# A change to a kernel

A Trainium2 kernel in raw Bass. Each change is traced through the code before it is run; then its result is given, and at the end why.

## The inputs

From the reference program:

~~~python
kernel_name = 'mk_seq_postln_d1_jaxref_r8_7a7bdb'
~~~

The reference program's inputs, by name, type and shape:

~~~text
L0_attn_x: float32 [4, 1024, 128]
L0_attn_time_decay: float32 [128]
L0_attn_time_first: float32 [128]
L0_attn_time_mix_k: float32 [1, 1, 128]
L0_attn_time_mix_v: float32 [1, 1, 128]
L0_attn_time_mix_r: float32 [1, 1, 128]
L0_attn_W_key: float32 [128, 128]
L0_attn_W_value: float32 [128, 128]
L0_attn_W_receptance: float32 [128, 128]
L0_attn_W_output: float32 [128, 128]
L0_ffn_centroids: float32 [8, 128]
L0_ffn_routing_bias: float32 [8]
L0_ffn_Wfc_r: float32 [8, 512, 128]
L0_ffn_Wproj_r: float32 [8, 128, 512]
L0_ffn_Wfc_sh: float32 [2, 512, 128]
L0_ffn_Wproj_sh: float32 [2, 128, 512]
~~~

## The kernel

This version passes the check below. Parts that the changes do not touch are left out, as marked.

~~~python
from contextlib import ExitStack
import numpy as np
import concourse.bass as bass
from concourse import mybir
ALU = mybir.AluOpType
ACT = mybir.ActivationFunctionType
AX_X = mybir.AxisListType.X
F32 = mybir.dt.float32
F16 = mybir.dt.float16
I32 = mybir.dt.int32
U32 = mybir.dt.uint32
P = 128
B, T, C = 4, 1024, 128
TOKENS = B * T
CH = 512
TILES = CH // P
CHUNKS = TOKENS // CH
HALVES = T // CH
NT = TOKENS // P
E = 8
NS = 2
TOP_K = 2
FF = 512
FC = FF // P
SF = NS * FC
UT = 256
UH = UT // P
CAP = TOKENS + UT
ROW = 2 * C + 2
DUMP = E * CAP
UNITS = (TOP_K * TOKENS + E * (UT - 1)) // UT
RING = 4
BODY = 2 * RING
assert (UNITS + 1) % BODY == 0
EXPERT_BITS = E.bit_length() - 1
EPS = 1e-5
RSQRT_LINKS = 8
SW = 64.0
SX = 64.0
SH = 16.0
K_ID, K_I8, K_EB, K_EN, K_IU, K_END = np.cumsum([0, P, TILES * E, E, E, UNITS]).tolist()
class Chunk:
    def __init__(self, half, par):
        self.half, self.par, self.n = half, par, half * 2 + par
class Unit:
    def __init__(self, g, j):
        self.g, self.j = g, j
        self.n = g * BODY + (j - 1)
        self.buf = (j - 1) % RING
        self.turn = g * (BODY // RING) + (j - 1) // RING
        self.first = isinstance(g, int) and self.n < RING
    def back(self, k):
        return Unit(self.g, self.j - k)
FIRST_UNITS = [Unit(0, j) for j in range(1, BODY)]
LAST_UNIT = Unit((UNITS + 1) // BODY - 1, BODY - 1)
PASSES = (UNITS + 1) // BODY
LAST0, LAST1 = (Chunk(CHUNKS // 2 - 1, i) for i in range(2))
def build(nc, xT, w_att, vecs, w_sh, w_rt, cent, bias, kf, kh, kid, out):
    ctx = ExitStack()
    with ctx:
        def sb(name, shape, dt=F32):
            return ctx.enter_context(nc.sbuf_tensor(name, shape, dt))
        def sem(name):
            return ctx.enter_context(nc.semaphore(name))
        sorted_x = nc.dram_tensor("sorted_x", (DUMP + UT, ROW), F16, kind="Internal").ap()
        routed_y = nc.dram_tensor("routed_y", (TOKENS * TOP_K, C), F32, kind="Internal").ap()
# ... lines 67 to 73 left out
        before = half_consts[:, P:2 * P]
# ... lines 75 to 89 left out
        xt = [sb(f"xt{i}", [P, CH + 1]) for i in range(2)]
        state = [sb(f"state{i}", [P, 3, CH + 1]) for i in range(2)]
        diff = sb("diff", [P, 2, CH])
        relu = sb("relu", [P, 2, 2, CH])
        expd = sb("expd", [P, 2, 2, CH])
# ... lines 95 to 177 left out
        ps = ctx.enter_context(nc.psum_tensor("ps", [P, 8, 512], F32))
        K, V, R, ATT = (ps[:, i, :] for i in range(4))
        HID = [hid[i // 2][:, i % 2 * CH:(i % 2 + 1) * CH] for i in range(4)]
        TR = ps[:, 4, :].bitcast(F16).rearrange("p (s n) -> p s n", s=2)
        FCB = [ps[:, 5 + i, :] for i in range(2)]
        Y = ps[:, 7, :]
        LOGIT = ps[:, 3, 0:TILES * E]
        RANK = ps[:, 2, 64:64 + TILES * E]
        TOTAL = ps[:, 2, 128:128 + E]
        FCU = [ps[:, 2 * i:2 * i + 2, :].rearrange("p b n -> p (b n)") for i in range(2)]
        TRU = [ps[:, 4 + i, 0:UT].bitcast(F16).rearrange("p (s n) -> p s n", s=2) for i in range(2)]
        YU = [ps[:, 6 + i, 0:UH * C] for i in range(2)]
# ... lines 190 to 203 left out
        carried = sem("carried")
        sums_carried = sem("sums_carried")
        o_done, p_done, q_done = sem("o_done"), sem("p_done"), sem("q_done")
        diff_done = sem("diff_done")
        relu_done = sem("relu_done")
        first_relu = sem("first_relu")
        exp_state = sem("exp_state")
        exp_out = sem("exp_out")
# ... lines 212 to 215 left out
        aq_done = sem("aq_done")
# ... lines 217 to 293 left out
        def _(sp):
            def load_chunk(c):
                first = isinstance(c.half, int) and c.half == 0
                if not first:
                    sp.wait_ge(att_ready, c.n - 1)
                src = xT[:, bass.ds(c.half, 1), c.par * CH:c.par * CH + CH + 1]
                sp.dma_start(xt[c.par][:, :], src.rearrange("p a n -> p (a n)")).then_inc(xt_in[c.par], 16)
                if not first:
                    sp.wait_ge(w_low, c.n - 1)
                sp.dma_start(stage[c.par][:, :],
                             w_rt[bass.ds(c.n, 1), :, :].rearrange("a p n -> (a p) n")).then_inc(stage_in[c.par], 16)
# ... lines 305 to 324 left out
            def load_unit(u):
                r = sp.value_load(unit_row[0:1, bass.ds(u.n, 1)], min_val=0, max_val=DUMP)
                if not u.first:
                    sp.wait_ge(u_turned, u.n - RING + 1)
                    sp.wait_ge(u_ids, u.n - RING + 1)
                sp.dma_start(xs[u.buf][:, :, :],
                             sorted_x[bass.ds(r, UT), :].rearrange("(j p) w -> p j w", p=P)).then_inc(xs_in[u.buf], 16)
# ... lines 332 to 344 left out
            for n in range(CHUNKS):
                if n < CHUNKS - 2:
                    sp.wait_ge(fin_done, (n + 1) * TILES)
                elif n == CHUNKS - 2:
                    sp.wait_ge(fin_done, (n + 1) * TILES - 1)
                    sp.wait_ge(fin_last, 1)
# ... lines 351 to 356 left out
        def _(pe):
            def mix_x(c, i, bank, ready):
                nc.tensor.matmul(bank, att_w[:, i, 0, :], xt[c.par][:, 1:CH + 1], start=True, stop=False)
                nc.tensor.matmul(bank, att_w[:, i, 1, :], xt[c.par][:, 0:CH], start=False, stop=True).then_inc(ready, 1)
            def turn(c):
                pe.wait_ge(rows_done, c.n * 2 + 2)
                for s in range(2):
                    for t in range(TILES):
                        mm = nc.tensor.transpose(TR[:, s, t * P:(t + 1) * P], rows[c.par][:, t, s * C:(s + 1) * C], ident_h)
                mm.then_inc(turned, 1)
            def route(c):
                pe.wait_ge(x1t_done, c.n + 1)
                for t in range(TILES):
                    for i, (s, w) in enumerate(((0, 0), (0, 1), (1, 0))):
                        mm = nc.tensor.matmul(LOGIT[:, t * E:(t + 1) * E], x1t[c.par][:, s, t * P:(t + 1) * P], cent_w[:, w, :],
                                              start=(t == 0 and i == 0), stop=(i == 2), skip_group_check=True)
                mm.then_inc(logit_ready, 1)
            def rank(c):
                pe.wait_ge(chosen_done, c.n + 1)
                for t in range(TILES):
                    for s in range(t + 1):
                        nc.tensor.matmul(RANK[:, t * E:(t + 1) * E], before if s == t else ones_h, chosen[:, s * E:(s + 1) * E],
                                         start=(t == 0), stop=(s == t), skip_group_check=True)
                for s in range(TILES):
                    mm = nc.tensor.matmul(TOTAL, ones_h, chosen[:, s * E:(s + 1) * E], start=False, stop=(s == TILES - 1),
                                          skip_group_check=True)
                mm.then_inc(rank_ready, 1)
            def shared_fc(c, f):
                n = c.n * SF + f
                if not (isinstance(n, int) and n < 2):
                    pe.wait_ge(hid_done, n - 1)
                for i, (w, s) in enumerate(((0, 0), (0, 1), (1, 0))):
                    mm = nc.tensor.matmul(FCB[f % 2], sh_w[:, w, f * P:(f + 1) * P], x1t[c.par][:, s, :],
                                          start=(i == 0), stop=(i == 2))
                mm.then_inc(fc_ready, 1)
            def shared_proj(c, f):
                if f == 0 and not (isinstance(c.n, int) and c.n == 0):
                    pe.wait_ge(base_done, c.n)
                pe.wait_ge(hid_done, c.n * SF + f + 1)
                for t in range(TILES):
                    mm = nc.tensor.matmul(Y[:, t * C:(t + 1) * C], HID[f % 4][:, t * P:(t + 1) * P], sh_raw[:, 1, f * P:(f + 1) * P],
                                          start=(f == 0 and t == 0), stop=(f == SF - 1), skip_group_check=True)
                mm.then_inc(proj_done, 1)
            def attend_out(c):
                for t in range(TILES):
                    if t % (TILES // 2) == 0:
                        pe.wait_ge(gated_done, c.n * 2 + t // (TILES // 2) + 1)
                    o = ATT[:, t * P:(t + 1) * P]
                    nc.tensor.matmul(o, gated[:, t * P:(t + 1) * P], att_raw[:, 3, :], start=(t == 0), stop=False, skip_group_check=True)
                    mm = nc.tensor.matmul(o, xt[c.par][:, 1 + t * P:1 + (t + 1) * P], ident, start=False, stop=True,
                                          skip_group_check=True)
                mm.then_inc(att_ready, 1)
# ... lines 409 to 434 left out
            def mix_k(c):
                pe.wait_ge(xt_in[c.par], c.half * 16 + 16)
                if not (isinstance(c.n, int) and c.n == 0):
                    pe.wait_ge(diff_done, c.n * 2)
                mix_x(c, 0, K, k_ready)
# ... lines 440 to 456 left out
            def unit_turn(u):
                pe.wait_ge(xs_in[u.buf], (u.turn + 1) * 16)
                if not (isinstance(u.n, int) and u.n < 2):
                    pe.wait_ge(u_xt, u.n - 1)
                for s in range(2):
                    for k in range(UH):
                        mm = nc.tensor.transpose(TRU[u.buf % 2][:, s, k * P:(k + 1) * P], xs[u.buf][:, k, s * C:(s + 1) * C], ident_h)
                mm.then_inc(u_turned, 1)
            def experts_of(n):
                words = nc.values_load_multi_w_load_instructions(
                    codes[0:1, bass.ds(n, 1), :].rearrange("p a n -> p (a n)"), engines=[mybir.EngineType.PE],
                    min_val=0, max_val=E ** (RING + 1) - 1)[1]
                return [(words[0] >> (EXPERT_BITS * i)) & (E - 1) for i in range(RING + 1)] + \
                       [(words[1] >> (EXPERT_BITS * i)) & (E - 1) for i in range(1, RING + 1)]
            def expert_weights(e, s, layer):
                return rt_w[:, bass.ds(e, 1), s, layer * FF:(layer + 1) * FF].rearrange("p a n -> p (a n)")
            def unit_fc(u, e):
                b = u.buf % 2
                w = [expert_weights(e, s, 0) for s in range(2)]
                pe.wait_ge(u_xt, u.n + 1)
                for f in range(FC):
                    if f % 2 == 0 and not (isinstance(u.n, int) and u.n < 2):
                        pe.wait_ge(u_hid, u.n * 2 - 3 + f // 2)
                    for i, (a, s) in enumerate(((0, 0), (0, 1), (1, 0))):
                        mm = nc.tensor.matmul(FCU[b][:, f * UT:(f + 1) * UT], w[a][:, f * P:(f + 1) * P], x1t[b][:, s, 0:UT],
                                              start=(f % 2 == 0 and i == 0), stop=(i == 2), skip_group_check=True)
                    if f % 2 == 1:
                        mm.then_inc(u_fc, 1)
# ... lines 485 to 504 left out
            unit_turn(FIRST_UNITS[0])
            for n, u in enumerate(FIRST_UNITS[1:], 1):
                unit_turn(u)
                unit_fc(u.back(1), e[n - 1])
                if n > 1:
                    unit_proj(u.back(2), e[n - 2])
            with pe.Fori(1, PASSES) as g:
                e = experts_of(g * BODY - 3)
                for j in range(BODY):
                    u = Unit(g, j)
                    unit_turn(u)
                    unit_fc(u.back(1), e[j + 1])
                    unit_proj(u.back(2), e[j])
            e = experts_of(UNITS - 2)
            unit_fc(LAST_UNIT, e[1])
            unit_proj(LAST_UNIT.back(1), e[0])
            unit_proj(LAST_UNIT, e[1])
        @block.scalar
        def _(act):
            def relus(c, s):
                act.wait_ge(diff_done, c.n * 2 + 2)
                nc.scalar.activation(relu[:, s, :, :], diff[:, :, :], ACT.Relu, scale=1.0 - 2.0 * s).then_inc(relu_done, 1)
            def first_relus(d):
                act.wait_ge(diff_done, d + 1)
                nc.scalar.activation(relu[:, 0, d, :], diff[:, d, :], ACT.Relu).then_inc(first_relu, 1)
                nc.scalar.activation(relu[:, 1, d, :], diff[:, d, :], ACT.Relu, scale=-1.0).then_inc(relu_done, 1)
                act.wait_ge(first_relu, d + 1)
                act.wait_ge(relu_done, d + 1)
            def exps_state():
                nc.scalar.activation(expd[:, :, 0, :], relu[:, :, 0, :], ACT.Exp, scale=-1.0).then_inc(exp_state, 1)
            def exps_out():
                nc.scalar.activation(expd[:, :, 1, :], relu[:, :, 1, :], ACT.Exp, scale=-1.0).then_inc(exp_out, 1)
            def gates(c):
                act.wait_ge(r_ready, c.n + 1)
                nc.scalar.activation(exp_r[:, :], R, ACT.Exp, scale=-1.0).then_inc(gate_done, 1)
            def high_weights(c):
                act.wait_ge(stage_in[c.par], c.half * 16 + 16)
                nc.scalar.activation(rt_w[:, bass.ds(c.n, 1), 0, :].rearrange("p a n -> p (a n)"), stage[c.par][:, :],
                                     ACT.Copy, scale=SW).then_inc(w_high, 1)
            def scaled_weights(c):
                nc.scalar.activation(stage[c.par][:, :], stage[c.par][:, :], ACT.Copy, scale=SW).then_inc(w_scaled, 1)
            def normalise(c):
                act.wait_ge(norm_done, c.n * 2 + 2)
                for t in range(TILES):
                    nc.scalar.activation(x1[c.par][:, t, :], ATT[:, t * P:(t + 1) * P], ACT.Identity,
                                         bias=shift[:, t:t + 1], scale=rstd[:, t:t + 1]).then_inc(x1_done, 1)
            def copy_turned(c):
                act.wait_ge(turned, c.n + 1)
                nc.scalar.activation(x1t[c.par][:, :, :], TR, ACT.Copy).then_inc(x1t_done, 1)
            def squash(c):
                act.wait_ge(logits_done, c.n * 2 + 2)
                nc.scalar.activation(exps_l[:, :, :], logits[:, :, :], ACT.Exp, scale=-1.0).then_inc(expl_done, 1)
            def shared_gelu(c, f):
                n = c.n * SF + f
                act.wait_ge(fc_ready, n + 1)
                if not (isinstance(n, int) and n < 4):
                    act.wait_ge(proj_done, n - 3)
                nc.scalar.activation(HID[f % 4], FCB[f % 2], ACT.Gelu, scale=1.0 / (SW * SX)).then_inc(hid_done, 1)
            def step(c, q, n):
                if q is not None:
                    squash(q)
                    shared_gelu(q, 0)
                    shared_gelu(q, 1)
                if c is not None:
                    high_weights(c)
                if q is not None:
                    shared_gelu(q, 2)
                    shared_gelu(q, 3)
                if c is not None:
                    scaled_weights(c)
                if q is not None:
                    for f in range(4, SF - 2):
                        shared_gelu(q, f)
                for s in range(2):
                    if n is not None:
                        relus(n, s)
                    if q is not None:
                        shared_gelu(q, SF - 2 + s)
                if c is not None:
                    normalise(c)
                if n is not None:
                    act.wait_ge(relu_done, n.n * 2 + 2)
                    exps_state()
                    exps_out()
                if c is not None:
                    copy_turned(c)
                if n is not None:
                    gates(n)
            act.wait_ge(att_in, 32)
            nc.scalar.activation(decay[:, :], vec[:, 0:1], ACT.Exp).then_inc(decay_done, 1)
            first_relus(0)
            exps_state()
            first_relus(1)
            exps_out()
            gates(Chunk(0, 0))
            step(Chunk(0, 0), None, Chunk(0, 1))
            step(Chunk(0, 1), Chunk(0, 0), Chunk(1, 0))
            with act.Fori(1, CHUNKS // 2 - 1) as h:
                step(Chunk(h, 0), Chunk(h - 1, 1), Chunk(h, 1))
                step(Chunk(h, 1), Chunk(h, 0), Chunk(h + 1, 0))
            step(LAST0, Chunk(CHUNKS // 2 - 2, 1), LAST1)
            step(LAST1, LAST0, None)
            step(None, LAST1, None)
            act.wait_ge(gap_done, CHUNKS)
            nc.scalar.activation(gap_e[:, :], gap[:, :], ACT.Exp, scale=-1.0).then_inc(gapt_done, 1)
            def unit_xt(u):
                act.wait_ge(u_turned, u.n + 1)
                if not (isinstance(u.n, int) and u.n < 2):
                    act.wait_ge(u_fc, u.n * 2 - 2)
                nc.scalar.activation(x1t[u.buf % 2][:, :, 0:UT], TRU[u.buf % 2], ACT.Copy).then_inc(u_xt, 1)
            def unit_gelu(u):
                b = u.buf % 2
                for h in range(2):
                    part = slice(h * 2 * UT, (h + 1) * 2 * UT)
                    act.wait_ge(u_fc, u.n * 2 + 1 + h)
                    if not (isinstance(u.n, int) and u.n < 2):
                        act.wait_ge(u_hidl, u.n * 2 - 3 + h)
                    nc.scalar.activation(hid[b][:, part], FCU[b][:, part], ACT.Gelu, scale=1.0 / (SW * SX)).then_inc(u_hid, 1)
            def unit_y(u):
                act.wait_ge(u_y, u.n + 1)
                if not u.first:
                    act.wait_ge(y_out[u.buf], u.turn * (16 * UH))
                nc.scalar.activation(ys[u.buf][:, :, :], YU[u.buf % 2], ACT.Copy, scale=1.0 / (SW * SH)).then_inc(u_ys, 1)
            act.wait_ge(hid_done, CHUNKS * SF)
            act.wait_ge(proj_done, CHUNKS * SF)
            unit_xt(FIRST_UNITS[0])
            for u in FIRST_UNITS[1:]:
                unit_xt(u)
                unit_gelu(u.back(1))
                if u.n > 1:
                    unit_y(u.back(2))
            with act.Fori(1, PASSES) as g:
                for j in range(BODY):
                    u = Unit(g, j)
                    unit_xt(u)
                    unit_gelu(u.back(1))
                    unit_y(u.back(2))
            unit_gelu(LAST_UNIT)
            unit_y(LAST_UNIT.back(1))
            unit_y(LAST_UNIT)
            def roots(n):
                act.wait_ge(f_var, n + 1)
                nc.scalar.activation(root[:, :], var_e[:, :], ACT.Sqrt).then_inc(f_root, 1)
            def finish(n, i):
                act.wait_ge(f_norm, n * 2 + 2)
                k = n * 2 + i
                if k >= 4:
                    act.wait_ge(stored[k % 4], k // 4 * 16)
                for t in range(TILES - 1 if k == CHUNKS - 2 else TILES):
                    j = i * TILES + t
                    nc.scalar.activation(fin[k % 4][:, t, :], total[n][:, j, :], ACT.Identity,
                                         bias=f_shift[n % 2][:, j:j + 1], scale=f_rstd[n % 2][:, j:j + 1]).then_inc(fin_done, 1)
            roots(0)
            for n in range(CHUNKS // 2):
                finish(n, 0)
                if n < CHUNKS // 2 - 1:
                    finish(n, 1)
                    roots(n + 1)
        @block.vector
        def _(dve):
            v = nc.vector
            def per_tile(x):
                return x.rearrange("p (t e) -> p t e", e=E)
            def scan_max(c):
                S = state[c.par]
                if c.par == 1:
                    dve.wait_ge(o_done, c.n)
                    v.tensor_copy(S[:, 0, 0:1], state[0][:, 0, CH:CH + 1]).then_inc(carried, 1)
                    dve.wait_ge(carried, c.half + 1)
                dve.wait_ge(k_ready, c.n + 1)
                v.tensor_tensor_scan(S[:, 0, 1:CH + 1], w_row[:, :], K, S[:, 0, 0:1], ALU.add, ALU.max).then_inc(o_done, 1)
                dve.wait_ge(o_done, c.n + 1)
                v.scalar_tensor_tensor(out=diff[:, 0, :], in0=S[:, 0, 0:CH], scalar=neg_w[:, 0:1], in1=K,
                                       op0=ALU.add, op1=ALU.subtract).then_inc(diff_done, 1)
                v.scalar_tensor_tensor(out=diff[:, 1, :], in0=K, scalar=vec[:, 1:2], in1=S[:, 0, 0:CH],
                                       op0=ALU.add, op1=ALU.subtract).then_inc(diff_done, 1)
            def values_state(c):
                dve.wait_ge(v_ready, c.n + 1)
                dve.wait_ge(exp_state, c.n + 1)
                v.tensor_tensor(b2v[:, :], V, expd[:, 0, 0, :], ALU.mult).then_inc(b2v_done, 1)
            def values_out(c):
                dve.wait_ge(exp_out, c.n + 1)
                v.tensor_tensor(bv[:, :], V, expd[:, 1, 1, :], ALU.mult).then_inc(bv_done, 1)
            def scan_p(c):
                S = state[c.par]
                if c.par == 1:
                    dve.wait_ge(q_done, c.n)
                    v.tensor_copy(S[:, 1:3, 0:1], state[0][:, 1:3, CH:CH + 1]).then_inc(sums_carried, 1)
                    dve.wait_ge(sums_carried, c.half + 1)
                dve.wait_ge(b2v_done, c.n + 1)
                v.tensor_tensor_scan(S[:, 1, 1:CH + 1], expd[:, 1, 0, :], b2v[:, :], S[:, 1, 0:1], ALU.mult, ALU.add).then_inc(p_done, 1)
            def scan_q(c):
                S = state[c.par]
                v.tensor_tensor_scan(S[:, 2, 1:CH + 1], expd[:, 1, 0, :], expd[:, 0, 0, :], S[:, 2, 0:1], ALU.mult, ALU.add).then_inc(q_done, 1)
            def old_part(c):
                dve.wait_ge(q_done, c.n + 1)
                v.tensor_tensor(aq[:, :], state[c.par][:, 2, 0:CH], expd[:, 0, 1, :], ALU.mult).then_inc(aq_done, 1)
            def denominators(c):
                dve.wait_ge(aq_done, c.n + 1)
                v.tensor_tensor(den[:, :], aq[:, :], expd[:, 1, 1, :], ALU.add).then_inc(den_done, 1)
            def join(c):
                dve.wait_ge(gate_done, c.n + 1)
                dve.wait_ge(den_done, c.n + 1)
                v.scalar_tensor_tensor(out=both[:, :], in0=exp_r[:, :], scalar=1.0, in1=den[:, :],
                                       op0=ALU.add, op1=ALU.mult).then_inc(both_done, 1)
            def gated_out(c, q):
                dve.wait_ge(both_done, c.n + 1)
                for i in range(2):
                    half = slice(i * CH // 2, (i + 1) * CH // 2)
                    v.reciprocal(inverse[:, half], both[:, half]).then_inc(inverse_done, 1)
                    if i == 0:
                        dve.wait_ge(num_done, c.n + 1)
                    elif q is not None:
                        choose_max(q)
                    dve.wait_ge(inverse_done, c.n * 2 + i + 1)
                    v.tensor_tensor(gated[:, half], num[:, half], inverse[:, half], ALU.mult).then_inc(gated_done, 1)
            def moments(n, w, eps, bst_s, mv_s, var_s):
                dve.wait_ge(bst_s, n * w + w)
                v.tensor_tensor(ln_d[:, 0:w], bst[:, 0:w, 1], bst[:, 0:w, 4], ALU.subtract).then_inc(mv_s, 1)
                v.tensor_tensor(ln_s[:, 0:w], bst[:, 0:w, 2], bst[:, 0:w, 5], ALU.add).then_inc(mv_s, 1)
                v.tensor_tensor(ln_m[:, 0:w], bst[:, 0:w, 1], bst[:, 0:w, 4], ALU.add).then_inc(mv_s, 1)
                dve.wait_ge(mv_s, n * 5 + 1)
                v.tensor_tensor(ln_q[:, 0:w], ln_d[:, 0:w], ln_d[:, 0:w], ALU.mult).then_inc(mv_s, 1)
                dve.wait_ge(mv_s, n * 5 + 2)
                v.tensor_scalar(ln_e[:, 0:w], ln_s[:, 0:w], 1.0 / C, eps, ALU.mult, ALU.add).then_inc(mv_s, 1)
                dve.wait_ge(mv_s, n * 5 + 5)
                v.scalar_tensor_tensor(out=var_e[:, 0:w], in0=ln_q[:, 0:w], scalar=0.25, in1=ln_e[:, 0:w],
                                       op0=ALU.mult, op1=ALU.add).then_inc(var_s, 1)
            def rsqrt(c, rs_s, norm_s, between):
                done = [0]
                def link(ins):
                    ins.then_inc(rs_s, 1)
                    if done[0] < len(between):
                        between[done[0]]()
                    done[0] += 1
                    dve.wait_ge(rs_s, c.n * RSQRT_LINKS + done[0])
                dve.wait_ge(var_done, c.n + 1)
                link(v.tensor_scalar(root[:, 0:TILES].bitcast(I32), var_e[:, 0:TILES].bitcast(I32), -0.5, float(0x5f3759df),
                                     ALU.mult, ALU.add))
                y, var, square, part = (x[:, 0:TILES] for x in (root, var_e, rs_a, rs_b))
                link(v.tensor_tensor(square, y, y, ALU.mult))
                link(v.scalar_tensor_tensor(out=part, in0=square, scalar=-0.5, in1=var, op0=ALU.mult, op1=ALU.mult))
                link(v.scalar_tensor_tensor(out=y, in0=part, scalar=1.5, in1=y, op0=ALU.add, op1=ALU.mult))
                link(v.tensor_tensor(square, y, y, ALU.mult))
                link(v.tensor_tensor(part, square, var, ALU.mult))
                link(v.tensor_scalar(square, part, 0.375, -1.25, ALU.mult, ALU.add))
                link(v.tensor_tensor(square, square, part, ALU.mult))
                last = v.scalar_tensor_tensor(out=rstd[:, 0:TILES], in0=square, scalar=1.875, in1=y, op0=ALU.add, op1=ALU.mult)
                last.then_inc(norm_s, 1)
                dve.wait_ge(norm_s, c.n * 2 + 1)
                v.scalar_tensor_tensor(out=shift[:, 0:TILES], in0=ln_m[:, 0:TILES], scalar=-0.5, in1=rstd[:, 0:TILES],
                                       op0=ALU.mult, op1=ALU.mult).then_inc(norm_s, 1)
            def norm_stats(c):
                dve.wait_ge(att_ready, c.n + 1)
                for t in range(TILES):
                    v.bn_stats(bst[:, t, :], ATT[:, t * P:(t + 1) * P]).then_inc(bst_done, 1)
                moments(c.n, TILES, EPS, bst_done, mv_done, var_done)
            def split_rows(c):
                for i in range(2):
                    half = slice(i * TILES // 2, (i + 1) * TILES // 2)
                    x = x1[c.par][:, half, :]
                    dve.wait_ge(x1_done, c.n * TILES + half.stop)
                    if i == 0 and not (isinstance(c.half, int) and c.half == 0):
                        dve.wait_ge(scattered[c.par], c.half * (TILES * TOP_K * 16))
                    v.tensor_scalar(rows[c.par][:, half, 0:C], x, SX, None, ALU.mult).then_inc(high_done, 1)
                    dve.wait_ge(high_done, c.n * 2 + i + 1)
                    v.scalar_tensor_tensor(out=rows[c.par][:, half, C:2 * C], in0=x, scalar=SX, in1=rows[c.par][:, half, 0:C],
                                           op0=ALU.mult, op1=ALU.subtract).then_inc(rows_done, 1)
            def take_logits(c):
                dve.wait_ge(logit_ready, c.n + 1)
                v.tensor_scalar(logits[:, 0, :], LOGIT, 1.0 / (SW * SX), None, ALU.mult).then_inc(logits_done, 1)
                v.scalar_tensor_tensor(out=logits[:, 1, :], in0=LOGIT, scalar=1.0 / (SW * SX), in1=bias_row[:, :],
                                       op0=ALU.mult, op1=ALU.add).then_inc(logits_done, 1)
            def choose(c):
                dve.wait_ge(expl_done, c.n + 1)
                v.tensor_scalar(exps_1[:, :, :], exps_l[:, :, :], 1.0, None, ALU.add).then_inc(exp1_done, 1)
                dve.wait_ge(exp1_done, c.n + 1)
                v.reciprocal(scores[:, :, :], exps_1[:, :, :]).then_inc(scores_done, 1)
                dve.wait_ge(scores_done, c.n + 1)
            def choose_max(c):
                for t in range(TILES):
                    v.max(top[:, t, :], scores[:, 1, t * E:(t + 1) * E]).then_inc(top_done, 1)
                dve.wait_ge(top_done, c.n * TILES + TILES)
            def choose_index(c):
                for t in range(TILES):
                    v.max_index(top_i[:, t, :], top[:, t, :], scores[:, 1, t * E:(t + 1) * E]).then_inc(topi_done, 1)
            def top_floats(c):
                dve.wait_ge(topi_done, c.n * TILES + TILES)
                v.tensor_copy(top_f[:, :, :].rearrange("p k t -> p t k"), top_i[:, :, 0:TOP_K]).then_inc(topf_done, 1)
            def one_hots(c):
                dve.wait_ge(topf_done, c.n + 1)
                for k in range(TOP_K):
                    v.tensor_tensor(per_tile(hot[:, k, :]), per_tile(iota8),
                                    top_f[:, k, :].unsqueeze(2).to_broadcast([P, TILES, E]), ALU.is_equal).then_inc(hot_done, 1)
            def either(c):
                dve.wait_ge(hot_done, c.n * 2 + 2)
                v.tensor_tensor(chosen[:, :], hot[:, 0, :], hot[:, 1, :], ALU.add).then_inc(chosen_done, 1)
            def gaps(c):
                v.tensor_tensor(hot_s[:, :, :], hot[:, :, :],
                                scores[:, 0:1, :].to_broadcast([P, TOP_K, TILES * E]), ALU.mult).then_inc(hots_done, 1)
                dve.wait_ge(hots_done, c.n + 1)
                v.tensor_reduce(got[:, :, :], hot_s[:, :, :].rearrange("p k (t e) -> p k t e", e=E), AX_X, ALU.add).then_inc(got_done, 1)
                dve.wait_ge(got_done, c.n + 1)
                v.tensor_tensor(gap[:, bass.ds(c.n * TILES, TILES)], got[:, 0, :], got[:, 1, :], ALU.subtract).then_inc(gap_done, 1)
            def slot_steps(c):
                def add_taken():
                    dve.wait_ge(rank_ready, c.n + 1)
                    if not (isinstance(c.n, int) and c.n == 0):
                        dve.wait_ge(taken_done, c.n)
                    v.tensor_tensor(per_tile(slot_e[:, :]), per_tile(RANK), taken[:, :].unsqueeze(1).to_broadcast([P, TILES, E]),
                                    ALU.add).then_inc(slote_done, 1)
                def take():
                    dve.wait_ge(slote_done, c.n + 1)
                    v.tensor_tensor(taken[:, :], TOTAL, taken[:, :], ALU.add).then_inc(taken_done, 1)
                def pick():
                    v.tensor_tensor(hot_r[:, :, :], hot[:, :, :],
                                    slot_e[:, :].unsqueeze(1).to_broadcast([P, TOP_K, TILES * E]), ALU.mult).then_inc(hotr_done, 1)
                def reduce():
                    dve.wait_ge(hotr_done, c.n + 1)
                    v.tensor_reduce(slot_f[:, :, :], hot_r[:, :, :].rearrange("p k (t e) -> p k t e", e=E), AX_X, ALU.add).then_inc(slotf_done, 1)
                def to_int():
                    dve.wait_ge(slotf_done, c.n + 1)
                    v.tensor_copy(slot[c.par][:, :, :], slot_f[:, :, :]).then_inc(slot_done, 1)
                return [add_taken, take, pick, reduce, to_int]
            def add_shared(c):
                dve.wait_ge(proj_done, c.n * SF + SF)
                v.scalar_tensor_tensor(out=base[:, bass.ds(c.n * TILES, TILES), :], in0=Y.rearrange("p (t d) -> p t d", d=C),
                                       scalar=0.5, in1=x1[c.par][:, :, :],
                                       op0=ALU.mult, op1=ALU.add).then_inc(base_done, 1)
            def step(c, q, n):
                if n is not None and q is not None:
                    dve.wait_ge(relu_done, n.n * 2)
                    scan_max(n)
                if c is not None:
                    values_state(c)
                if c is not None and q is not None:
                    values_out(c)
                if q is not None:
                    take_logits(q)
                if c is not None:
                    scan_p(c)
                if q is not None:
                    choose(q)
                if c is not None:
                    scan_q(c)
                    if q is None:
                        values_out(c)
                    old_part(c)
                if q is not None:
                    choose_max(q)
                if c is not None:
                    denominators(c)
                    join(c)
                    gated_out(c, None)
                if q is not None:
                    choose_index(q)
                    top_floats(q)
                    one_hots(q)
                    either(q)
                if n is not None and q is None:
                    scan_max(n)
                steps = slot_steps(q) if q is not None else []
                if c is not None:
                    norm_stats(c)
                    rsqrt(c, rs_step, norm_done, steps)
                else:
                    for s in steps:
                        s()
                if q is None:
                    low_shared()
                if q is not None:
                    gaps(q)
                if c is not None:
                    split_rows(c)
                if q is not None and c is None:
                    units_table()
                if q is not None:
                    add_shared(q)
            def low_shared():
                v.scalar_tensor_tensor(out=sh_w[:, 1, :], in0=sh_raw[:, 0, :], scalar=SW, in1=sh_w[:, 0, :],
                                       op0=ALU.mult, op1=ALU.subtract).then_inc(prep, 1)
            def units_table():
                tab = [0]
                def link(ins):
                    ins.then_inc(table, 1)
                    tab[0] += 1
                    dve.wait_ge(table, tab[0])
                dve.wait_ge(taken_done, CHUNKS)
                v.tensor_copy(end_row[:, :], taken[:, :]).then_inc(ends_ready, 1)
                dve.wait_ge(scattered[0], CHUNKS // 2 * (TILES * TOP_K * 16))
                v.tensor_copy(rows[0][:, :, 0:2 * C], rows[1][:, :, 0:2 * C]).then_inc(copy_done, 1)
                link(v.tensor_tensor(cnt_f[:, :], taken[:, :], consts[:, K_EN:K_EN + E], ALU.add))
                link(v.tensor_copy(cnt_i[:, :], cnt_f[:, :]))
                link(v.tensor_scalar(tile_i[:, :], cnt_i[:, :], UT.bit_length() - 1, None, ALU.logical_shift_right))
                link(v.tensor_copy(tile_f[:, :], tile_i[:, :]))
                link(v.tensor_tensor_scan(cum[:, :], ones8[:, :], tile_f[:, :], 0.0, ALU.mult, ALU.add))
                cum_b = cum[:, :].unsqueeze(1).to_broadcast([P, UNITS, E])
                link(v.tensor_tensor(past[:, :, :], iota_u.unsqueeze(2).to_broadcast([P, UNITS, E]), cum_b, ALU.is_ge))
                link(v.tensor_reduce(unit_e[:, :], past[:, :, :], AX_X, ALU.add))
                link(v.tensor_tensor(past_c[:, :, :], past[:, :, :], cum_b, ALU.mult))
                link(v.tensor_reduce(unit_s[:, :], past_c[:, :, :], AX_X, ALU.max))
                link(v.tensor_tensor(unit_j[:, :], iota_u, unit_s[:, :], ALU.subtract))
                link(v.tensor_scalar(unit_r[:, :], unit_e[:, :], float(CAP), None, ALU.mult))
                link(v.scalar_tensor_tensor(out=unit_r2[:, :], in0=unit_j[:, :], scalar=float(UT), in1=unit_r[:, :],
                                            op0=ALU.mult, op1=ALU.add))
                link(v.tensor_scalar(unit_row[:, :], unit_r2[:, :], float(DUMP), None, ALU.min))
                link(v.memset(unit_w[:, UNITS:UNITS + 2 * RING], 0.0))
                link(v.tensor_scalar(unit_w[:, 0:UNITS], unit_e[:, :], float(E - 1), None, ALU.min))
                link(v.scalar_tensor_tensor(out=code2[:, :], in0=unit_w[:, 1:UNITS + 2 * RING - 1], scalar=float(E),
                                            in1=unit_w[:, 0:UNITS + 2 * RING - 2], op0=ALU.mult, op1=ALU.add))
                link(v.scalar_tensor_tensor(out=code4[:, :], in0=code2[:, 2:UNITS + RING + 2], scalar=float(E ** 2),
                                            in1=code2[:, 0:UNITS + RING], op0=ALU.mult, op1=ALU.add))
                link(v.scalar_tensor_tensor(out=codes[:, :, 0], in0=unit_w[:, RING:UNITS + RING], scalar=float(E ** RING),
                                            in1=code4[:, 0:UNITS], op0=ALU.mult, op1=ALU.add))
                v.scalar_tensor_tensor(out=codes[:, :, 1], in0=unit_w[:, 2 * RING:UNITS + 2 * RING], scalar=float(E ** RING),
                                       in1=code4[:, RING:UNITS + RING], op0=ALU.mult, op1=ALU.add).then_inc(table_ready, 1)
            count = [0]
            def counted(ins):
                ins.then_inc(prep, 1)
                count[0] += 1
            counted(v.memset(w_row[:, :], 0.0))
            counted(v.memset(state[0][:, 0, 0:1], -1e38))
            counted(v.memset(state[0][:, 1:3, 0:1], 0.0))
            counted(v.memset(ones8[:, :], 1.0))
            dve.wait_ge(att_in, 32)
            counted(v.tensor_scalar(one_minus[:, :], vec[:, 2:5], -1.0, 1.0, ALU.mult, ALU.add))
            dve.wait_ge(prep, count[0])
            for i in range(3):
                counted(v.tensor_scalar(att_w[:, i, 0, :], att_raw[:, i, :], vec[:, 2 + i:3 + i], None, ALU.mult))
                counted(v.tensor_scalar(att_w[:, i, 1, :], att_raw[:, i, :], one_minus[:, i:i + 1], None, ALU.mult))
                if i == 0:
                    assert count[0] == PREP_K
            assert count[0] == PREP_MIX
            dve.wait_ge(decay_done, 1)
            counted(v.tensor_scalar(neg_w[:, :], decay[:, :], -1.0, None, ALU.mult))
            dve.wait_ge(prep, count[0])
            counted(v.tensor_scalar(w_row[:, :], w_row[:, :], neg_w[:, 0:1], None, ALU.add))
            dve.wait_ge(prep, count[0])
            scan_max(Chunk(0, 0))
            dve.wait_ge(consts_in, 48)
            dve.wait_ge(shared_in, 48)
            counted(v.tensor_copy(taken[:, :], consts[:, K_EB:K_EB + E]))
            counted(v.tensor_scalar(cent_w[:, 0, :], cent_raw[:, :], SW, None, ALU.mult))
            counted(v.tensor_scalar(sh_w[:, 0, :], sh_raw[:, 0, :], SW, None, ALU.mult))
            dve.wait_ge(prep, count[0])
            counted(v.scalar_tensor_tensor(out=cent_w[:, 1, :], in0=cent_raw[:, :], scalar=SW, in1=cent_w[:, 0, :],
                                           op0=ALU.mult, op1=ALU.subtract))
            assert count[0] == PREP_ALL - 1, count[0]
            step(Chunk(0, 0), None, Chunk(0, 1))
            step(Chunk(0, 1), Chunk(0, 0), Chunk(1, 0))
            with dve.Fori(1, CHUNKS // 2 - 1) as h:
                step(Chunk(h, 0), Chunk(h - 1, 1), Chunk(h, 1))
                step(Chunk(h, 1), Chunk(h, 0), Chunk(h + 1, 0))
            step(LAST0, Chunk(CHUNKS // 2 - 2, 1), LAST1)
            step(LAST1, LAST0, None)
            step(None, LAST1, None)
            dve.wait_ge(gapt_done, 1)
            v.tensor_scalar(gap_1[:, :], gap_e[:, :], 1.0, None, ALU.add).then_inc(mix_step, 1)
            dve.wait_ge(mix_step, 1)
            v.reciprocal(gap_r[:, :], gap_1[:, :]).then_inc(mix_step, 1)
            dve.wait_ge(mix_step, 2)
            v.tensor_scalar(mix[:, 0, :], gap_r[:, :], 0.5, None, ALU.mult).then_inc(mix_done, 1)
            v.tensor_scalar(mix[:, 1, :], gap_r[:, :], -0.5, 0.5, ALU.mult, ALU.add).then_inc(mix_done, 1)
            def unit_split(u):
                b = u.buf % 2
                for h in range(2):
                    part = slice(h * 2 * UT, (h + 1) * 2 * UT)
                    dve.wait_ge(u_hid, u.n * 2 + 1 + h)
                    if h == 0 and not (isinstance(u.n, int) and u.n < 2):
                        dve.wait_ge(u_y, u.n - 1)
                    v.tensor_scalar(hid_h[b][:, part], hid[b][:, part], SH, None, ALU.mult).then_inc(u_hidh, 1)
                    dve.wait_ge(u_hidh, u.n * 2 + 1 + h)
                    v.scalar_tensor_tensor(out=hid_l[b][:, part], in0=hid[b][:, part], scalar=SH, in1=hid_h[b][:, part],
                                           op0=ALU.mult, op1=ALU.subtract).then_inc(u_hidl, 1)
            for u in FIRST_UNITS:
                unit_split(u)
            with dve.Fori(1, PASSES) as g:
                for j in range(BODY):
                    unit_split(Unit(g, j))
            def first_result(t):
                v.scalar_tensor_tensor(out=acc[0][:, t, :], in0=yl[:, t, 0:C], scalar=mix[:, 0, t:t + 1], in1=base[:, t, :],
                                       op0=ALU.mult, op1=ALU.add).then_inc(acc_0, 1)
            def second_result(k, t):
                j = k * TILES + t
                v.scalar_tensor_tensor(out=total[k // 2][:, k % 2 * TILES + t, :], in0=yl[:, j, C:2 * C], scalar=mix[:, 1, j:j + 1],
                                       in1=acc[k % 4][:, t, :], op0=ALU.mult, op1=ALU.add).then_inc(total_done, 1)
            def chunk_stats(k):
                dve.wait_ge(total_done, (k + 1) * TILES)
                for t in range(TILES):
                    j = k % 2 * TILES + t
                    v.bn_stats(bst[:, j, :], total[k // 2][:, j, :]).then_inc(f_bst, 1)
            def norm_steps(n):
                def guess():
                    dve.wait_ge(f_root, n + 1)
                    v.reciprocal(rs_y[:, :], root[:, :]).then_inc(f_rs, 1)
                def half_square():
                    dve.wait_ge(f_rs, n * 3 + 1)
                    v.scalar_tensor_tensor(out=rs_a[:, :], in0=rs_y[:, :], scalar=-0.5, in1=rs_y[:, :],
                                           op0=ALU.mult, op1=ALU.mult).then_inc(f_rs, 1)
                def times_var():
                    dve.wait_ge(f_rs, n * 3 + 2)
                    v.tensor_tensor(rs_b[:, :], rs_a[:, :], var_e[:, :], ALU.mult).then_inc(f_rs, 1)
                def newton():
                    dve.wait_ge(f_rs, n * 3 + 3)
                    if n > 1:
                        dve.wait_ge(fin_done, (n - 1) * 2 * TILES)
                    v.scalar_tensor_tensor(out=f_rstd[n % 2][:, :], in0=rs_b[:, :], scalar=1.5, in1=rs_y[:, :],
                                           op0=ALU.add, op1=ALU.mult).then_inc(f_norm, 1)
                def shifts():
                    dve.wait_ge(f_norm, n * 2 + 1)
                    v.scalar_tensor_tensor(out=f_shift[n % 2][:, :], in0=ln_m[:, :], scalar=-0.5, in1=f_rstd[n % 2][:, :],
                                           op0=ALU.mult, op1=ALU.mult).then_inc(f_norm, 1)
                return [guess, half_square, times_var, newton, shifts]
            dve.wait_ge(mix_done, 2)
            dve.wait_ge(yl_in[0], 16)
            for t in range(TILES):
                first_result(t)
            for n in range(CHUNKS // 2):
                steps = norm_steps(n - 1) if n > 0 else []
                for k in (2 * n, 2 * n + 1):
                    if k == 0:
                        dve.wait_ge(acc_0, TILES)
                    else:
                        dve.wait_ge(acc_done, k)
                    for t in range(TILES):
                        second_result(k, t)
                        if k % 2 == 0 and t < len(steps):
                            steps[t]()
                    if k % 2 == 0:
                        for step_left in steps[TILES:]:
                            step_left()
                    chunk_stats(k)
                moments(n, 2 * TILES, EPS / 4, f_bst, f_mv, f_var)
            n = CHUNKS // 2 - 1
            for last_step in norm_steps(n):
                last_step()
            dve.wait_ge(f_norm, n * 2 + 2)
            for i in range(2):
                dve.wait_ge(stored[2 + i], 16)
# ... lines 1044 to 1048 left out
        def _(pool):
            g_ = nc.gpsimd
            def hold_wait(i):
                g_.tensor_tensor(waiter[:, i, :], no_ids[:, :], no_ids[:, :], ALU.add)
            def numerator_a(c):
                pool.wait_ge(p_done, c.n + 1)
                pool.wait_ge(exp_out, c.n + 1)
                g_.tensor_tensor(ap_[:, :], expd[:, 0, 1, :], state[c.par][:, 1, 0:CH], ALU.mult).then_inc(ap_done, 1)
            def numerator_b(c):
                pool.wait_ge(ap_done, c.n + 1)
                pool.wait_ge(bv_done, c.n + 1)
                g_.tensor_tensor(num[:, :], ap_[:, :], bv[:, :], ALU.add).then_inc(num_done, 1)
            def low_weights(c):
                high, low = (rt_w[:, bass.ds(c.n, 1), s, :].rearrange("p a n -> p (a n)") for s in range(2))
                pool.wait_ge(w_high, c.n + 1)
                pool.wait_ge(w_scaled, c.n + 1)
                hold_wait(0)
                g_.tensor_tensor(low, stage[c.par][:, :], high, ALU.subtract).then_inc(w_low, 1)
            def result_rows(c, k, src):
                if k == 0:
                    pool.wait_ge(rows_done, c.n * 2 + 2)
                    pool.wait_ge(slot_done, c.n + 1)
                    if not (isinstance(c.half, int) and c.half == 0):
                        pool.wait_ge(scattered[c.par], c.half * (TILES * TOP_K * 16))
                elif src == c.par:
                    pool.wait_ge(scattered[c.par], c.half * (TILES * TOP_K * 16) + TILES * 16)
                else:
                    pool.wait_ge(copy_done, 1)
# ... lines 1077 to 1079 left out
            def scatter(c, k, src):
                for t in range(TILES):
                    g_.indirect_dma_start(sorted_x, bass.IndirectOffsetOnAxis(ap=slot[c.par][:, k, t:t + 1].bitcast(U32), axis=0),
                                          rows[src][:, t, :], None).then_inc(scattered[c.par], 16)
            def step(c, q):
                if c is not None:
                    numerator_a(c)
                    numerator_b(c)
                    low_weights(c)
                if q is not None:
                    for k in range(TOP_K):
                        src = 0 if c is None and k == 1 else q.par
                        result_rows(q, k, src)
                        hold_wait(0)
                        scatter(q, k, src)
# ... lines 1095 to 1105 left out
            def unit_ids(u):
                pool.wait_ge(xs_in[u.buf], (u.turn + 1) * 16)
                if not u.first:
                    pool.wait_ge(y_out[u.buf], u.turn * (16 * UH))
                g_.tensor_tensor(unit_id[u.buf][:, :], xs[u.buf][:, :, 2 * C:ROW].bitcast(I32).rearrange("p k a -> p (k a)"),
                                 no_ids[:, :], ALU.add).then_inc(u_ids, 1)
            def put_results(u):
                for k in range(UH):
                    g_.indirect_dma_start(routed_y, bass.IndirectOffsetOnAxis(ap=unit_id[u.buf][:, k:k + 1].bitcast(U32), axis=0),
                                          ys[u.buf][:, k, :], None, bounds_check=TOKENS * TOP_K - 1,
                                          oob_is_err=False).then_inc(y_out[u.buf], 16)
            def ids_and_put(u):
                pool.wait_ge(u_ids, u.n)
                pool.wait_ge(u_ys, u.n)
                unit_ids(u)
                put_results(u.back(1))
# ... lines 1122 to 1130 left out
            def first_results(n):
                tiles = slice(n * TILES, (n + 1) * TILES)
                pool.wait_ge(yl_in[n], 16)
                if n >= 3:
                    pool.wait_ge(acc_done, n - 2)
                g_.tensor_tensor(weighted[n % 2][:, :, :], yl[:, tiles, 0:C], mix[:, 0, tiles].unsqueeze(2).to_broadcast([P, TILES, C]),
                                 ALU.mult).then_inc(weighted_done, 1)
                pool.wait_ge(weighted_done, n)
                if n >= 4:
                    pool.wait_ge(total_done, (n - 3) * TILES)
                g_.tensor_tensor(acc[n % 4][:, :, :], weighted[n % 2][:, :, :], base[:, tiles, :], ALU.add).then_inc(acc_done, 1)
# ... lines 1142 to 1144 left out
PREP_K, PREP_MIX, PREP_ALL = 7, 11, 18
def kernel(**inputs):
# ... lines 1147 to 1156 left out
    def layers(fc, proj):
        n = fc.shape[0]
        one = fc.transpose(0, 2, 1)
        two = proj.reshape(n, C, FC, P).transpose(0, 3, 2, 1).reshape(n, P, FF)
        return _np.stack([one, two], axis=2)
# ... lines 1162 to 1167 left out
    kf[:, K_I8:K_I8 + TILES * E] = _np.tile(_np.arange(E), TILES)
# ... lines 1169 to 1176 left out
    for name, arr in dict(xT=xT, w_att=w_att, vecs=vecs, w_sh=w_sh, w_rt=w_rt, cent=cent, bias=bias, kf=kf, kh=kh, kid=kid).items():
        arr = _np.ascontiguousarray(arr)
        arrays[f"in_{name}"] = arr
        args.append(nc.dram_tensor(f"in_{name}", arr.shape, _mybir.dt.from_np(arr.dtype), kind="ExternalInput").ap())
    args.append(nc.dram_tensor("out_0", (B, T, C), _mybir.dt.float32, kind="ExternalOutput").ap())
# ... lines 1182 to 1185 left out
~~~

## The check

Each version is built for the chip and then run in the instruction-level simulator with its race detector on. The run must end, and the outputs must be finite and agree with the reference within bounds. A version can fail by a data race, a semaphore race, a deadlock, NaN or inf, wrong values, a read of memory that it has not written, or a refusal by the build. The simulator fills memory that was never written with NaN and refuses most reads of bytes that still belong to an earlier tile. The race detector takes semaphore waits and drains, with what follows from them, as order. Queue order serves between TensorE's matmuls and transposes, except in the row-tile case below; on another engine it does not order a compute instruction's write after an earlier compute instruction's read, whatever the distance. It also counts as data races, when nothing orders them, two engines on one PSUM bank and 32-partition quadrant, reads included; two matmuls from different row tiles of one tiling mode into one bank and quadrant; and two Pool instructions in which different Q7 cores both read or both write the same 16 partitions, the cores being counted from each operand's start partition. A wait on an engine's compute instruction covers its earlier compute instructions. Most reads of SBUF or PSUM bytes last written under another tensor's name are refused, padding included.

## Change 1, to the kernel above

~~~diff
--- before.py
+++ after.py
@@ -687,14 +687,15 @@
                 v.tensor_tensor(bv[:, :], V, expd[:, 1, 1, :], ALU.mult).then_inc(bv_done, 1)
             def scan_p(c):
                 S = state[c.par]
-                if c.par == 1:
-                    dve.wait_ge(q_done, c.n)
-                    v.tensor_copy(S[:, 1:3, 0:1], state[0][:, 1:3, CH:CH + 1]).then_inc(sums_carried, 1)
-                    dve.wait_ge(sums_carried, c.half + 1)
                 dve.wait_ge(b2v_done, c.n + 1)
                 v.tensor_tensor_scan(S[:, 1, 1:CH + 1], expd[:, 1, 0, :], b2v[:, :], S[:, 1, 0:1], ALU.mult, ALU.add).then_inc(p_done, 1)
             def scan_q(c):
                 S = state[c.par]
+                if c.par == 1:
+                    dve.wait_ge(q_done, c.n)
+                    dve.wait_ge(p_done, c.n)
+                    v.tensor_copy(S[:, 1:3, 0:1], state[0][:, 1:3, CH:CH + 1]).then_inc(sums_carried, 1)
+                    dve.wait_ge(sums_carried, c.half + 1)
                 v.tensor_tensor_scan(S[:, 2, 1:CH + 1], expd[:, 1, 0, :], expd[:, 0, 0, :], S[:, 2, 0:1], ALU.mult, ALU.add).then_inc(q_done, 1)
             def old_part(c):
                 dve.wait_ge(q_done, c.n + 1)
@@ -842,20 +843,19 @@
                 if q is not None:
                     take_logits(q)
                 if c is not None:
-                    scan_p(c)
+                    scan_q(c)
                 if q is not None:
                     choose(q)
                 if c is not None:
-                    scan_q(c)
+                    old_part(c)
+                    scan_p(c)
                     if q is None:
                         values_out(c)
-                    old_part(c)
-                if q is not None:
-                    choose_max(q)
-                if c is not None:
                     denominators(c)
                     join(c)
-                    gated_out(c, None)
+                    gated_out(c, q)
+                elif q is not None:
+                    choose_max(q)
                 if q is not None:
                     choose_index(q)
                     top_floats(q)
~~~

### Trace

1. Hunks in order.
   - `scan_p` loses the par-1 block: the `q_done` wait, the carry copy of `state[0][:, 1:3, CH:CH + 1]`, and the `sums_carried` increment and wait.
   - `scan_q` gains that block, plus `dve.wait_ge(p_done, c.n)`.
   - The vector `step` becomes `scan_q`, `choose`, `old_part`, `scan_p`, then `values_out` when `q is None`, then `denominators`, `join`, `gated_out(c, q)`. `choose_max` runs inside `gated_out`, or alone when `c` is None. Buffers touched: `state`, `expd`, `b2v`, `aq`, `top`. Shapes are unchanged.

2. Carry, chunk 1 (par 1, half 0). `q_done` ≥ 1 and `p_done` ≥ 1 are the two scans of chunk 0, so both last columns exist. The copy raises `sums_carried` to 1, and `c.half + 1` = 1 is met. Chunk 3 waits for 3, 3 and 2; chunk 7 for 7, 7 and 4. `scan_p` comes later on the same engine, so its `S[:, 1, 0:1]` is covered by the same wait. The even chunks use the memset column, covered by the `prep` waits. The carry closes.

3. Could the carry overwrite a column still being read? `state[1][:, 1, 0:CH]` of two chunks before is read by Pool in `numerator_a`. `gated_out` of that chunk waited `num_done`, whose producer followed `ap_done`. The `S[:, 2, 0:1]` reads precede a waited `q_done`. Row 2 of `state` is read by `old_part`, and `denominators` waits `aq_done`. In the other direction, `scan_q` and `scan_p` of the next even chunk overwrite `state[0]` after the copy, and `sums_carried` has been waited. Closed.

4. `b2v` and `expd` after the move of `scan_p`. Formerly the wait on `q_done` in `old_part` covered `scan_p`. Now `scan_p` follows `old_part`. The next covering wait is `dve.wait_ge(den_done, c.n + 1)` in `join`: `denominators` is issued after `scan_p`, and a wait on it covers earlier vector instructions. So the next `values_state` may overwrite `b2v`. ACT overwrites `expd` only after `normalise`, which waits `norm_done`, later still. Closed.

5. `choose_max` inside `gated_out`. It reads `scores`, and `choose` ended with the `scores_done` wait. It writes `top`, whose earlier reader was covered by `topi_done` in `top_floats`. It waits for its own `top_done` count, and runs once per `q`: through `gated_out`, or through the `elif` for the last chunk. `choose_index` follows. Closed.

6. Does `old_part` have its operand? It reads `expd[:, 0, 1, :]`, written by `exps_out`, which raises `exp_out`. Its only printed wait is `dve.wait_ge(q_done, c.n + 1)`. With `q` present, `values_out(c)` runs before `take_logits` and waits `exp_out` ≥ c.n + 1, so chunks 1 to 7 are covered.

7. First trip, `step(Chunk(0, 0), None, Chunk(0, 1))`: the early `values_out` is skipped, as are `take_logits` and `choose`. The vector order is `values_state` (`v_ready` ≥ 1, `exp_state` ≥ 1), `scan_q`, `old_part` (`q_done` ≥ 1), `scan_p`, and only then `values_out` with `exp_out` ≥ 1. Formerly `values_out` stood before `old_part`.

8. Does `exp_state` imply `exp_out`? On ACT the start is `first_relus(0)`, `exps_state()`, `first_relus(1)`, `exps_out()`. The increment of `exp_state` comes before two more relus and the second exponential, so it covers nothing later. `q_done` comes from the vector engine itself. `v_ready` comes from TensorE; its body is left out, and no printed line ties chunk 0's V to `exps_out`. The `prep`, `consts_in` and `shared_in` waits are earlier and not from ACT's exponential. So ACT's write of `expd[:, :, 1, :]` and the vector read of `expd[:, 0, 1, :]` have no order. The Trainium skill's architecture page says engines run in parallel and synchronise only through semaphores.

9. What shows first? These bytes have no earlier writer, so a read ahead of ACT would meet NaN. ACT is still busy with two relus and an exponential after `exp_state`, while the vector engine does one product and one scan, so the two are close in time. The unordered pair exists on every schedule; the stale contents depend on timing.

10. Other first-trip places: `denominators` reads `expd[:, 1, 1, :]` after `values_out`, so it is covered; Pool waits `exp_out` itself. No wait cycle appears: `p_done` of the previous chunk is already issued.

11. Forecast: the unordered read in chunk 0's `old_part` against `exps_out` ranks first, as a data race; a NaN or unwritten read is the lesser, timing-bound possibility.

Verdict before the run: it fails with a data race (chance of passing: 4 in 100).

### Result

The version failed with a data race.

~~~text
RaceCondition: Single-core race (core 0)
READ(expd) without proper synchronization with prior op WRITE(expd) which is Activation instruction #7, but this READ is only synchronized with Activation instructions through #4.
Prior Instruction I-3833 : ACT Activation wait:S[relu_done]>=2 out=[dt.float32@expd_set+512:[[2048, 128], [1024, 2], [1, 512]]] in=[dt.float32@relu_set+512:[[2048, 128], [1024, 2], [1, 512]], 0, -1, 0] func=ActivationFunctionType.Exp  update:S[exp_out]++1
Current Instruction I-4577 : DVE TensorTensor wait:S[q_done]>=1 out=[dt.float32@aq_set:[[512, 128], [1, 512]]] in=[dt.float32@state0_set+1026:[[1539, 128], [1, 512]], dt.float32@expd_set+512:[[2048, 128], [1, 512]]] op=AluOpType.mult  update:S[aq_done]++1
~~~

## Trying a fix

Steps 6 to 8 of the trace found this fault. The read I-4577 is chunk 0's `old_part`, waiting only `q_done` >= 1; the write I-3833 is `exps_out`, Activation instruction #7, raising `exp_out`. The read is synchronised only through #4. A repair has to supply the `exp_out` wait in `old_part`, where it serves every chunk and keeps the new order.

~~~diff
--- before.py
+++ after.py
@@ -699,4 +699,5 @@
                 v.tensor_tensor_scan(S[:, 2, 1:CH + 1], expd[:, 1, 0, :], expd[:, 0, 0, :], S[:, 2, 0:1], ALU.mult, ALU.add).then_inc(q_done, 1)
             def old_part(c):
+                dve.wait_ge(exp_out, c.n + 1)
                 dve.wait_ge(q_done, c.n + 1)
                 v.tensor_tensor(aq[:, :], state[c.par][:, 2, 0:CH], expd[:, 0, 1, :], ALU.mult).then_inc(aq_done, 1)
~~~

`exp_out` >= 1 orders the product after chunk 0's `exps_out`. For later chunks the early `values_out` has already waited for the same count. ACT raises `exp_out` again only after `normalise` has waited for `norm_done`, so the count cannot race. `exps_out` there needs nothing from `old_part`, so no cycle arises. The remaining risk is a second fault in the moved scans or in `gated_out(c, q)`, but their waits close on the printed lines. Chance of passing: 91 in 100.

The patched version passed the check.

The run confirms that the `exp_out` wait ends the reported race and that no second fault shows in the check; the patched version was not run on a chip. The patch cures the fault and keeps the change. Chunk 0's `scan_p`, which does not read `exps_out`'s bytes, now also stands behind that wait. For chunks 1 to 7 the wait repeats one already met in `values_out`. Two sentences before the run said too much. `old_part` is not the only place for the wait: by the printed lines, the late `values_out(c)` moved ahead of `old_part(c)` would supply it too. And a later chunk's `exps_out` does stand behind `old_part` of the chunk before, through `norm_done`; it needs nothing from `old_part` of its own chunk, which is why no cycle arises.

## Why change 1 failed

The deciding rule is in the Trainium skill's architecture page, and the message shows it broken: engines run independently and only semaphores order them. Before the change, with `q is None`, the late `values_out(c)` ran just ahead of `old_part(c)`, and its `dve.wait_ge(exp_out, c.n + 1)` protected the read. On a chip the read could take bytes not yet written, depending on timing (not run).

The trace in hindsight. The forecast was right, and by the true cause. Steps 7 and 8 decided it, and they hold: the late `values_out`, and the fact that `exp_state` says nothing about `exps_out`. Step 8 rested in part on the left-out TensorE body behind `v_ready`; the message's "only synchronized with Activation instructions through #4" settles that no order came from there. Step 9's "close in time" is a guess that no run measured, and its NaN possibility is the same unordered read. The carry and `choose_max` moves, closed in steps 2 to 5, stand unchanged in the patched version, which passed.

To carry over. When calls are reordered under a condition such as `q is None`, list which call holds each semaphore wait and check, on every branch, that it, or another wait that covers the same instruction, still precedes every read or write that leaned on it, the first trip included.
